# A change to a kernel

A Trainium2 kernel in raw Bass. Each change is traced through the code before it is run; then its result is given, and at the end why.

## The inputs

From the reference program:

~~~python
kernel_name = 'mk_conv_seq_d4_conv_nchw64_r4_4caf64'
~~~

The reference program's inputs, by name, type and shape:

~~~text
x: float32 [8, 16, 64, 64]
L0_conv_gn_w: float32 [16]
L0_conv_gn_b: float32 [16]
L0_conv_gate_w: float32 [16, 16]
L0_conv_gate_b: float32 [16]
L0_conv_upd_w: float32 [16, 16]
L0_conv_upd_b: float32 [16]
L1_conv_w1: float32 [96, 16]
L1_conv_g1: float32 [96]
L1_conv_b1: float32 [96]
L1_conv_m1: float32 [96]
L1_conv_v1: float32 [96]
L1_conv_wd: float32 [96, 1, 3, 3]
L1_conv_g2: float32 [96]
L1_conv_b2: float32 [96]
L1_conv_m2: float32 [96]
L1_conv_v2: float32 [96]
L1_conv_we: float32 [8, 16, 96]
L1_conv_g3: float32 [16]
L1_conv_b3: float32 [16]
L1_conv_m3: float32 [16]
L1_conv_v3: float32 [16]
L1_conv_wr: float32 [8, 16]
L1_conv_br: float32 [8]
L2_conv_w1: float32 [16, 16, 3, 3]
L2_conv_b1: float32 [16]
L2_conv_ow1: float32 [18, 16, 3, 3]
L2_conv_ob1: float32 [18]
L2_conv_g1: float32 [16]
L2_conv_be1: float32 [16]
L2_conv_w2: float32 [16, 16, 3, 3]
L2_conv_b2: float32 [16]
L2_conv_ow2: float32 [18, 16, 3, 3]
L2_conv_ob2: float32 [18]
L2_conv_g2: float32 [16]
L2_conv_be2: float32 [16]
L3_conv_centers1: float32 [16, 144]
L3_conv_gamma1: float32 [16]
L3_conv_beta1: float32 [16]
L3_conv_centers2: float32 [16, 144]
L3_conv_gamma2: float32 [16]
L3_conv_beta2: float32 [16]
~~~

## The kernel

This version passes the check below. Parts that the changes do not touch are left out, as marked.

~~~python
from contextlib import ExitStack
import numpy as np
import concourse.bass as bass
from concourse import mybir
F32 = mybir.dt.float32
I32 = mybir.dt.int32
BF16 = mybir.dt.bfloat16
ALU = mybir.AluOpType
ACT = mybir.ActivationFunctionType
AX = mybir.AxisListType
P = 128
B, C, H, W = 8, 16, 64, 64
N = H * W
CH = 512
NCH = N // CH
PIECE = N // 4
CR = CH // W
HID, NT = 96, B * 96 // P
Q = 32
NG3 = HID // Q
NGRP = B * NG3
E = 8
K = 9
PW = W + 2
PADN = PW * PW
XW = W + 4
XN = XW * XW
BLK = 16
BR = H // BLK
# ... lines 30 to 33 left out
WB = [11, 11, 10]
NU = len(WB)
HALO = 3
XQ = W + 2 * HALO
SLOTS = 4
NB = H // SLOTS
KR = K * SLOTS
ER = KR + 3
TW = 22
SX = W // 2
NM = NB // 2
GR = 2 * SLOTS
MROWS = GR + 2
KP = 16
ZROWS = 12
NCHUNK = NB // 2
# ... lines 50 to 55 stand in the diff
SPAN = REACH + 1
NG = 5
VEC = {}
for name, width in [("gn_w", 1), ("gn_b", 1), ("gate_b", 1), ("upd_b", 1), ("g3", 1), ("b3", 1), ("m3", 1),
# ... lines 60 to 72 left out
CONST = {}
for name, width in [("ident", P), ("same_image", P), ("same_channel", P), ("same_pair", P),
                    ("blkhot", BLK), ("steps", 2 * SPAN + 1), ("rows", BR), ("columns", W), ("ident_q", Q), ("ramp", W),
                    ("minus_q", 1), ("image4", 4), ("limit", 1), ("minus_limit", 1), ("mid", 1)]:
    CONST[name] = (sum(w for _, w in CONST.values()), width)
NCONST = sum(w for _, w in CONST.values())
def constants():
    c = np.zeros((P, NCONST), np.float32)
    p = np.arange(P)
    def put(name, value):
        o, w = CONST[name]
# ... lines 84 to 88 left out
    put("blkhot", p[:, None] % BLK == np.arange(BLK)[None, :])
    put("steps", np.arange(-SPAN, SPAN + 1)[None, :])
    put("rows", BLK * np.arange(BR)[None, :])
# ... lines 92 to 94 left out
    first = np.array(X0)[np.searchsorted(X0, x, side="right") - 1]
    tap = p % KP
    kx = np.where(tap < K, tap % 3 - 1, 0)
    ramp = (x - first)[None, :] + kx[:, None] + HALO - XMID
# ... lines 99 to 107 left out
def build(nc, x, const, entries, vectors, weights, offset_weights, out):
    with ExitStack() as ctx:
# ... lines 110 to 112 left out
        def place(width, at=None):
            if at is None:
                at = taken[0]
# ... lines 116 to 118 left out
        def ap(at, dims, p0=0, pn=P):
            return bass.AP(arena, at + p0 * SIZE, [[SIZE, pn]] + [list(d) for d in dims])
        def cols(at, n, p0=0, pn=P):
            return ap(at, [[1, n]], p0, pn)
        CON = place(NCONST)
        VE = place(NVEC)
        WR = place(NWREP)
        def con(name, i=0, n=None):
            o, w = CONST[name]
            return cols(CON + o + i, w if n is None else n)
# ... lines 129 to 146 left out
        T_HID = [place(N) for _ in range(NT)]
        T_PAD = [place(PADN) for _ in range(4)]
        XIN = place(N)
# ... lines 150 to 157 left out
        YA = G + RING * 3 * GS
        XA = YA + N
        assert T_PAD[0] <= XA and XA + XN <= T_PAD[3]
        SAMP = XA + XN
        SPAR = 2 * GR * K * SX
# ... lines 163 to 171 left out
        RAW = YA
        D1 = SAMP + SPAR
        NATS = 4 * CH
        assert 8 * CH <= SPAR and 2 * NATS <= min(N, SPAR)
        PROJ = T_PAD[3] + PADN - 2 * CH
        xt_d = nc.dram_tensor("columns", [2, XQ, 4, H, C], F32, kind="Internal").ap()
        off_d = nc.dram_tensor("offsets", [2, B * KP, H, W], F32, kind="Internal").ap()
        batch_d = nc.dram_tensor("offsets_by_batch", [B, NB, 2 * INS], F32, kind="Internal").ap()
        flag_d = nc.dram_tensor("reach", [P, 8], F32, kind="Internal").ap()
# ... lines 181 to 188 stand in the diff
            return bass.AP(psum, bank * CH + off, [[8 * CH, P]] + [list(d) for d in dims])
        def sem(name):
            return ctx.enter_context(nc.semaphore(name))
        s_const, s_vec, s_wrep = sem("const_loaded"), sem("vec_loaded"), sem("weights_loaded")
# ... lines 193 to 215 left out
        s_xa = sem("layer_result_in_padded_image")
# ... lines 217 to 219 left out
        s_tp = sem("columns_turned")
        s_xta, s_xtv = sem("columns_copied_by_scalar"), sem("columns_copied_by_vector")
# ... lines 222 to 224 left out
        s_cv, s_cve = sem("offset_products_ready"), sem("offsets_written")
        s_d1 = sem("offsets_bounded")
        s_ds = [sem(f"bounded_offsets_stored_{m}") for m in range(4)]
# ... lines 228 to 237 left out
        s_nrm = sem("normed_relu_ready")
        s_dw3, s_cz = sem("distance_weights_ready"), sem("second_padding_cleared")
        s_sq, s_box = sem("squares_ready"), sem("box_sums_ready")
        s_dp, s_d2, s_dist = sem("distance_products_ready"), sem("squared_distances_ready"), sem("distances_ready")
# ... lines 242 to 249 stand in the diff
            return 0 if t >= 4 and half == 1 else 4
        STAT, MV, GV, NC_ = small(6 * NCH), small(4), small(4), small(4)
        ROUT, ROUTL = small(B * E), small(B * E)
        BN = small(3 * NT)
# ... lines 254 to 277 left out
        FHIT = FKEY + K * BLK
        FATTR = FHIT + K * BLK
        FREACH = FATTR + 6 * K * BLK
        FNUMBER = FREACH + 2 * K * BLK
        FTAP = FNUMBER + K * BLK
        assert FNUMBER + 5 * K * BLK <= IN_AT[2]
        REGION = 2 * CR
# ... lines 285 to 289 left out
        XP3 = D3 + N
        OUT3 = XP3 + 4 * PAIRN
        assert OUT3 + N <= XA
        W_DT = [place(K * P, SAMP), place(K * P, SAMP + K * P)]
        JUNK = SAMP + 2 * K * P
        def xa_rows(ch):
            return ap(XA + (ch * CR + 2) * XW + 2, [[XW, CR], [1, W]])
        def pad_rows(buf, row, col):
            return ap(buf + row * PW + col, [[PW, CR], [1, W]])
        def loaded(eng, at, low, high):
            return eng.value_load(cols(at, 1, 0, 1).bitcast(I32), min_val=low, max_val=high)
        def in_rows(n):
            return ER if n in (0, NB - 1) else KR
        def in_at(n, axis):
            return IN_AT[n % 3] + axis * in_rows(n) * W
        def in_count(L, n):
# ... lines 306 to 311 stand in the diff
            return ZB + (row - 1) % ZROWS * ZROW + blk * 64
        def fresh_rows(n):
            return (0 if n == 0 else SLOTS * n + 1), min(SLOTS * n + SLOTS + 1, H)
        def window_rows(n):
            first, end = fresh_rows(n)
            c = next(c for c, (a, b) in enumerate(CHUNKS) if a <= first < b)
            return c, ((0, 1), (1, end)) if n == 0 else ((first, end),)
        def spread_part(eng, c, a, b, i):
            return eng.tensor_scalar(ap(z_at(a, 0) + i * C, [[64, NBK], [ZROW, b - a], [1, C]]),
                                     ap(ZC + c % 2 * ZCS + (a - CHUNKS[c][0]) * C, [[ZCB, NBK], [C, b - a], [1, C]]),
                                     con("image4", i, 1), None, ALU.mult)
        def row_parts(bank, s, rho, y, rows):
            return ((ap(YA + y * W + WB[0] * s, [[W, rows], [TW, 2], [1, WB[0]]]),
                     ap_ps(bank, [[SX, rows], [WB[0], 2], [1, WB[0]]], rho * SX)),
                    (ap(YA + y * W + 2 * TW + WB[2] * s, [[W, rows], [1, WB[2]]]),
                     ap_ps(bank, [[SX, rows], [1, WB[2]]], rho * SX + 2 * WB[0])))
        UNITS = NB * NU
        @block.sync
        def _(sp):
            for i in range(4):
                sp.dma_start(cols(XIN + i * PIECE, PIECE),
                             x.rearrange("b c h w -> (b c) (h w)")[:, i * PIECE:(i + 1) * PIECE]
                             ).then_inc(s_x[i], 16)
            sp.dma_start(cols(CON, NCONST), const).then_inc(s_const, 16)
            sp.dma_start(cols(VE, NVEC), vectors).then_inc(s_vec, 16)
            sp.dma_start(cols(WR, NWREP), weights).then_inc(s_wrep, 16)
            sp.wait_ge(s_padz, 1)
            for first in (0, W + HALO):
                for r in range(2):
# ... lines 341 to 355 stand in the diff
                    sp.wait_ge(s_u, NB)
                def taps(ky, at, step, row, rows):
                    for axis in range(2):
                        sp.dma_start(bass.AP(batch_d.tensor, (2 * n * ER + axis * in_rows(n)) * W + at,
                                             [[2 * NB * INS, B], [step, 3], [1, rows * W]]),
                                     bass.AP(off_d.tensor, (axis * B * KP + 3 * (ky + 1)) * N + row * W,
                                             [[KP * N, B], [N, 3], [1, rows * W]])).then_inc(s_ar[n % 4], 16)
                for ky in (-1, 0, 1):
                    row = SLOTS * n - ky
                    first, end = max(row, 0), min(row + SLOTS, H)
                    at = 3 * (ky + 1) * SLOTS * W
                    taps(ky, at + (first - row) * W, SLOTS * W, first, end - first)
                    if first > row:
                        taps(ky, at, SLOTS * W, first, 1)
                    if end < row + SLOTS:
                        taps(ky, at + (end - row) * W, SLOTS * W, end - 1, 1)
                if n == 0:
                    taps(-1, KR * W, W, 0, 1)
                if n == NB - 1:
                    taps(1, KR * W, W, H - 1, 1)
            sp.wait_ge(s_c1, NCH * NT)
            sp.dma_start(cols(W_CONV[0], 2 * K * Q), offset_weights[0, :, 0:2 * K * Q]).then_inc(s_wc, 16)
# ... lines 378 to 385 stand in the diff
                store_offsets(L, 2)
                arrange_batch(L, 3)
                store_offsets(L, 3)
                arrange_batch(L, 4)
                sp.wait_ge(s_am, L + 1)
                sp.dma_start(flag_d, cols(FMAX, 8)).then_inc(s_fd, 16)
                for n in range(4, NB):
                    if n + 1 < NB:
                        arrange_batch(L, n + 1)
                sp.wait_ge(s_fd, 16 * (L + 1))
                sp.wait_ge(s_g, UNITS * L + NU * (NB - 2))
                sp.dma_start(cols(FALL, P * 8, 0, 1),
                             flag_d.rearrange("p k -> (p k)").unsqueeze(0)).then_inc(s_fb, 16)
                sp.dma_start(cols(FNUMBER, 5 * K * BLK, 0, 1),
                             entries.rearrange("k q -> (k q)").unsqueeze(0)).then_inc(s_fb, 16)
                if L == 0:
                    sp.dma_start(cols(W_CONV[1], 2 * K * Q + K * 64), offset_weights[1]).then_inc(s_wc, 16)
            for ch in range(NCH):
                sp.wait_ge(s_res, ch + 1)
                sp.dma_start(out.rearrange("b c h w -> (b c) (h w)")[:, ch * CH:(ch + 1) * CH],
                             cols(OUT3 + ch * CH, CH)).then_inc(s_out, 16)
            sp.wait_ge(s_out, 16 * NCH)
        @block.vector
        def _(dve):
            v = nc.vector
            count = [0]
            def link(ins):
                count[0] += 1
                ins.then_inc(s_v, 1)
                dve.wait_ge(s_v, count[0])
            def chunk_stats(src, ch):
                return v.bn_stats(cols(STAT + 6 * ch, 6), cols(src + ch * CH, CH))
            def channel_stats(shift=None):
                link(v.bn_aggr(cols(MV, 2), cols(STAT, 6 * NCH)))
                if shift is not None:
                    link(v.tensor_tensor(cols(MV, 1), cols(MV, 1), shift, ALU.add))
                v.scalar_tensor_tensor(cols(MV + 1, 1), cols(MV, 1), cols(MV, 1), cols(MV + 1, 1), ALU.mult,
                                       ALU.add).then_inc(s_stat, 1)
            def norm_coefficients(n, count_, gamma, beta, shift=None):
# ... lines 425 to 428 left out
                v.tensor_scalar(cols(GV + 2, 1), cols(GV + 2, 1), EPS, None, ALU.add).then_inc(s_var, 1)
# ... lines 430 to 457 left out
            v.tensor_scalar(cols(BV + 2 * NT, 1), vec("v3"), EPS, None, ALU.add).then_inc(s_bn, 1)
# ... lines 459 to 486 left out
            for ch in range(NCH):
# ... lines 488 to 490 left out
                v.scalar_tensor_tensor(cols(T0 + ch * CH, CH), ps(4 + ch % 4, 0, CH), vec("upd_b"),
                                       cols(T3 + ch * CH, CH), ALU.add, ALU.mult).then_inc(s_blend, 1)
# ... lines 493 to 500 left out
            v.tensor_tensor(ap(XIN, [[W, H], [1, W]]), ap(XIN, [[W, H], [1, W]]), ap(T1, [[1, H], [H, W]]),
                            ALU.add).then_inc(s_xsum, 1)
            def clip_hidden(t, half):
                first, end = (0, HALF_ROWS) if half == 0 else (HALF_ROWS, PW)
                dve.wait_ge(s_relu, NCH * t + (5 if half == 0 else NCH))
                part = cols(T_PAD[t % 4] + first * PW, (end - first) * PW)
                v.tensor_scalar(part, part, 6.0, None, ALU.min).then_inc(s_clip, 1)
            def clip_depthwise(t, half):
                dve.wait_ge(s_dwa, 8 * t + 4 * half + 4)
                part = cols(T_HID[t] + half * HALF, HALF)
                v.tensor_scalar(part, part, 6.0, None, ALU.min).then_inc(s_hid, 1)
            def route_and_mix():
                dve.wait_ge(s_xsum, 1)
                link(v.tensor_reduce(cols(XS, 1), cols(XIN, N), AX.X, ALU.add))
                v.tensor_tensor(ap(W_WR, [[E, B], [1, E]]), ap(WR + WREP["wr"][0], [[0, B], [1, E]]),
                                ap(CON + CONST["same_image"][0], [[C, B], [0, E]]), ALU.mult)
                v.tensor_copy(cols(W_XS, P), ap(XS, [[0, P]])).then_inc(s_pool_w, 1)
                dve.wait_ge(s_route, 1)
                v.scalar_tensor_tensor(ap(ROUTL, [[E, B], [1, E]]), ap_ps(0, [[E, B], [1, E]]), 1.0 / N,
                                       ap(VE + VEC["br"][0], [[0, B], [1, E]]), ALU.mult, ALU.add).then_inc(s_rl, 1)
                dve.wait_ge(s_rsig, 1)
                mixed = T_HID[5]
                for g_ in range(NG3):
                    ins = v.tensor_tensor(ap(mixed + g_ * B * E * C, [[E * C, B], [C, E], [1, C]]),
                                          ap(WR + WREP["we"][0] + g_ * E * C, [[0, B], [C, E], [1, C]]),
                                          ap(ROUT, [[E, B], [1, E], [0, C]]), ALU.mult)
                link(ins)
                dve.wait_ge(s_woz, 1)
                for g_ in range(NG3):
                    for odd in range(2):
                        ins = v.tensor_reduce(ap(W_OUT + (NG3 * odd + g_) * Q + odd * C, [[2 * NG3 * Q, B // 2], [1, C]]),
                                              ap(mixed + (g_ * B + odd) * E * C, [[2 * E * C, B // 2], [1, C], [C, E]]),
                                              AX.X, ALU.add)
# ... lines 534 to 545 left out
            v.memset(cols(XA, 2 * XW + 2), 0.0)
            v.memset(ap(XA + 3 * XW - 2, [[XW, H], [1, 4]]), 0.0)
            link(v.memset(cols(XA + (H + 2) * XW + 2, XN - (H + 2) * XW - 2), 0.0))
            for ch in range(NCH):
                dve.wait_ge(s_projn, ch + 1)
# ... lines 551 to 568 stand in the diff
                ins.then_inc(s_red, 1)
                if m == 3:
                    dve.wait_ge(s_red, 4 * (L + 1))
                    v.tensor_reduce(cols(FMAX, 8), ap(FM, [[1, 8], [8, 16]]), AX.X, ALU.max).then_inc(s_am, 1)
            def batch(L, n):
                rows = in_rows(n)
                tx, ty = in_at(n, 0), in_at(n, 1)
                dve.wait_ge(s_u, NB * L + n + 1)
                link(v.tensor_scalar(cols(tx, rows * W), cols(tx, rows * W), 1.0, 1.0, ALU.min, ALU.subtract))
                for u in range(NU):
                    unit = NU * n + u
                    part = lambda at: ap(at + u * TW, [[W, rows], [1, 2 * WB[u]]])
                    term = lambda d: ap(g_at(unit, d), [[TW, rows], [1, 2 * WB[u]]])
                    dve.wait_ge(s_nd, UNITS * L + unit + 1)
                    v.scalar_tensor_tensor(term(0), term(0), 0.0, part(tx), ALU.min, ALU.mult)
                    v.scalar_tensor_tensor(term(1), term(1), 1.0, part(tx), ALU.subtract, ALU.mult)
                    v.scalar_tensor_tensor(term(2), part(ty), 0.0, part(tx), ALU.min, ALU.mult).then_inc(s_g, 1)
# ... lines 586 to 595 left out
            def add_shared_rows(L, j):
                dve.wait_ge(s_yc, NM * L + j + 1)
                for s in range(2):
                    for own, new in row_parts(4 + 2 * (j % 2) + s, s, 0, GR * j - 1, 2):
                        ins = v.tensor_tensor(own, own, new, ALU.add)
# ... lines 601 to 612 left out
            def far_block(L):
# ... lines 614 to 622 left out
                v.scalar_tensor_tensor(every(FKEY, 1), every(FHIT, 1), -float(K * BLK + 1), every(FKEY, 1),
                                       ALU.mult, ALU.add).then_inc(s_fc, 1)
# ... lines 625 to 628 left out
                rows = ap(CON + CONST["rows"][0], [[1, BR], [0, W]])
# ... lines 630 to 639 left out
                v.tensor_tensor(ap(FW, [[C, B], [1, C]]),
                                ap(WR + WREP[f"cw{L}"][0] + kx * C + ky * (3 * C), [[0, B], [1, C]]),
                                ap(CON + CONST["same_image"][0], [[C, B], [0, C]]), ALU.mult).then_inc(s_rw, 1)
# ... lines 643 to 661 left out
                def row_of_neighbours(at_, j, first, end, sign):
# ... lines 663 to 665 left out
                    with dve.Fori(first, end) as i:
                        tent_before_relu(FTX, at_ + BPX, i)
                        at = (blk + ky + j + (1 - SPAN)) * XW + kx + i + (1 - SPAN)
# ... lines 669 to 686 left out
            def far_taps(L):
                dve.wait_ge(s_fb, 32 * (L + 1))
                flat = lambda at: cols(at, K * BLK, 0, 1)
                both = cols(FREACH, 2 * K * BLK, 0, 1)
                for i, axis in enumerate((1, 0)):
                    for h in range(2):
                        ins = v.tensor_reduce(ap(FREACH + i * K * BLK + h * 8, [[BLK, K], [1, 8]], 0, 1),
                                              ap(FALL + (axis * 4 + h * 2) * 128, [[8, K], [1, 8], [128, 2]], 0, 1),
                                              AX.X, ALU.max)
                link(ins)
                link(v.tensor_scalar(flat(FREACH + K * BLK), flat(FREACH + K * BLK), XMID, None, ALU.subtract))
                link(v.tensor_scalar(cols(FATTR, 2 * K * BLK, 0, 1), both, REACH - 2.0, None, ALU.min))
                link(v.scalar_tensor_tensor(both, both, 1.0, cols(FATTR, 2 * K * BLK, 0, 1), ALU.is_gt, ALU.mult))
                link(v.tensor_scalar(both, both, 1.0, None, ALU.add))
                link(v.tensor_tensor(flat(FHIT), flat(FREACH), flat(FREACH + K * BLK), ALU.max))
                link(v.tensor_scalar(flat(FHIT), flat(FHIT), 1.0, None, ALU.is_gt))
                link(v.tensor_reduce(cols(LAST, 1, 0, 1), flat(FHIT), AX.X, ALU.add))
                v.tensor_scalar(flat(FREACH + K * BLK), flat(FREACH + K * BLK), 1.0, None, ALU.add)
# ... lines 705 to 707 left out
                return loaded(dve, COUNT, 0, K * BLK)
# ... lines 709 to 712 left out
            def distance_weights(L):
                o = WR + WREP[f"dt{L}"][0]
                link(v.tensor_scalar(cols(o, K * C), cols(o, K * C), -2.0, None, ALU.mult))
                v.tensor_tensor(ap(W_DT[L], [[P, K], [C, B], [1, C]]), ap(o, [[C, K], [0, B], [1, C]]),
                                ap(CON + CONST["same_image"][0], [[0, K], [C, B], [0, C]]),
                                ALU.mult).then_inc(s_dw3, 1)
                link(v.tensor_tensor_reduce(cols(JUNK, K * C), cols(WR + WREP[f"cn{L}"][0], K * C),
# ... lines 720 to 727 stand in the diff
                    bound_offsets(L, m)
                    reach(L, m)
                for n in range(NB):
                    if n < 2:
                        spread_windows(L, n)
                    batch(L, n)
                    if n == 0:
                        bound_offsets(L, 3)
# ... lines 736 to 752 left out
                for ch in range(NCH):
                    dve.wait_ge(s_nrm, NCH * L + ch + 1)
                    v.tensor_tensor(xa_rows(ch), xa_rows(ch), ap(YA + ch * CH, [[W, CR], [1, W]]),
                                    ALU.add).then_inc(s_xa, 1)
            for L in range(2):
                layer2(L)
            def distance(L):
                dve.wait_ge(s_sq, L + 1)
                if L == 0:
                    sq = lambda dx: ap(SQ3 + XW + 1 + dx, [[XW, PW], [1, W]])
# ... lines 763 to 767 left out
                v.tensor_tensor(hs, hs, sq(2), ALU.add).then_inc(s_box, 1)
                for c in range(2):
                    for i in range(4):
                        dve.wait_ge(s_dp, NCH * L + 4 * c + i + 1)
                        v.tensor_scalar(cols(D3 + (2 * i + c) * CH, CH), ps(4 * c + i, 0, CH), cols(C2 + L, 1), D2_EPS,
                                        ALU.add, ALU.max).then_inc(s_d2, 1)
# ... lines 774 to 778 left out
                v.scalar_tensor_tensor(cols(MV + 1, 1), cols(MV, 1), cols(MV, 1), cols(MV + 1, 1), ALU.mult,
                                       ALU.add).then_inc(s_stat, 1)
# ... lines 781 to 788 left out
            dve.wait_ge(s_xa, 3 * NCH)
# ... lines 790 to 795 left out
            for ch in range(NCH):
                v.scalar_tensor_tensor(ap(D3 + ch * CH, [[W, CR], [1, W]]), ap(D3 + ch * CH, [[W, CR], [1, W]]),
                                       cols(NC_, 1), xa_rows(ch), ALU.mult, ALU.add).then_inc(s_fin, 1)
        @block.scalar
        def _(act):
# ... lines 801 to 811 left out
            for ch in range(NCH):
                act.wait_ge(s_gate, ch + 1)
                a.activation(cols(T1 + ch * CH, CH), ps(ch % 4, 0, CH), ACT.Sigmoid,
                             bias=vec("gate_b")).then_inc(s_g_act, 1)
                a.activation(ap(T2 + ch * CR, [[1, CR], [H, W]]), ap_ps(ch % 4, [[W, CR], [1, W]]), ACT.Sigmoid,
# ... lines 817 to 819 left out
            def hidden(t, chunks):
                if t == 3:
                    act.wait_ge(s_zp, 64)
                for ch in chunks:
                    act.wait_ge(s_c1, NCH * t + ch + 1)
                    a.activation(pad_rows(T_PAD[t % 4], ch * CR + 1, 1), ap_ps(ch % 4, [[W, CR], [1, W]]),
                                 ACT.Relu, bias=cols(BN + NT + t, 1), scale=cols(BN + t, 1)).then_inc(s_relu, 1)
            def depthwise_relu(t, half):
                for i in range(4):
# ... lines 829 to 831 left out
                    a.activation(cols(T_HID[t] + half * HALF + i * CH, CH), ps(dw_bank(t, half) + i, 0, CH), ACT.Relu,
# ... lines 833 to 835 left out
            for t in range(NT):
# ... lines 837 to 842 left out
                if t == 0:
                    act.wait_ge(s_rl, 1)
                    a.activation(cols(ROUT, B * E), cols(ROUTL, B * E), ACT.Sigmoid).then_inc(s_rsig, 1)
            for ch in range(NCH):
                act.wait_ge(s_proj, ch + 1)
                if ch >= 2:
                    act.wait_ge(s_xa, ch - 1)
# ... lines 850 to 865 stand in the diff
                tx = cols(in_at(n, 0), in_rows(n) * W)
                a.activation(tx, tx, ACT.Abs, bias=con("minus_q")).then_inc(s_u, 1)
            def y_terms(L, unit):
                n, u = divmod(unit, NU)
                if unit >= RING:
                    act.wait_ge(s_un, UNITS * L + unit - RING + 1)
                part = ap(in_at(n, 1) + u * TW, [[W, in_rows(n)], [1, 2 * WB[u]]])
                term = lambda d: ap(g_at(unit, d), [[TW, in_rows(n)], [1, 2 * WB[u]]])
                a.activation(term(0), part, ACT.Copy, scale=-1.0)
                a.activation(term(1), part, ACT.Abs).then_inc(s_nd, 1)
            def copy_samples(L, unit):
                n, u = divmod(unit, NU)
                w, bank = WB[u], unit % 2 * 2
# ... lines 879 to 882 left out
                ins = a.activation(ap(SAMP + n // 2 % 2 * SPAR + n % 2 * SLOTS * K * SX + u * WB[0],
                                      [[SR, 2], [SX, KR], [1, w]]),
                                   ap_ps(bank, [[CH, 2], [w, KR], [1, w]]), ACT.Copy)
                if edge:
                    ins = a.activation(ap(SE + u * WB[0], [[3 * SX, 2], [SX, 3], [1, w]]),
                                       ap_ps(bank, [[CH, 2], [w, 3], [1, w]], KR * w), ACT.Copy)
                ins.then_inc(s_se, 1)
            def copy_rows(L, j):
                rho = 1 if j == 0 else 2
                y = GR * j - 1 + rho
                act.wait_ge(s_ct, NM * L + j + 1)
                for s in range(2):
                    for own, new in row_parts(4 + 2 * (j % 2) + s, s, rho, y, min(GR * j + GR + 1, H) - y):
                        ins = a.activation(own, new, ACT.Copy)
# ... lines 897 to 905 stand in the diff
                distances(L, 0)
                for unit in range(RING - 1):
                    y_terms(L, unit)
                copy_offsets(L, 3)
                y_terms(L, RING - 1)
                distances(L, 1)
                act.wait_ge(s_xs[0], 64 * (L + 1))
                act.wait_ge(s_xs[1], 64 * (L + 1))
# ... lines 914 to 920 stand in the diff
                    if unit + RING < UNITS:
                        y_terms(L, unit + RING)
                    if u == NU - 1 and n + 2 < NB:
# ... lines 924 to 932 left out
            for L in range(2):
                if L == 0:
                    act.wait_ge(s_xa, 3 * NCH)
                    a.activation(cols(SQ3, XN), cols(XA, XN), ACT.Square).then_inc(s_sq, 1)
                else:
                    act.wait_ge(s_hp, 2)
                    for j in range(1, 4):
                        ins = a.activation(ap(XP3 + 1, [[PAIRN, 4], [1, W]], Q * j, Q),
                                           psum[Q * j:Q * (j + 1), 4 + j - 1, 0:4 * W].rearrange(
# ... lines 942 to 946 left out
                for c in range(2):
                    for i in range(4):
                        at = D3 + (2 * i + c) * CH
                        act.wait_ge(s_d2, NCH * L + 4 * c + i + 1)
                        a.activation(cols(at, CH), cols(at, CH), ACT.Sqrt).then_inc(s_dist, 1)
# ... lines 952 to 965 left out
        def _(pe):
            t_ = nc.tensor
            def group_sums(n, mask):
                pe.wait_ge(s_stat, n + 1)
                t_.matmul(ps(0, 0, 2), con(mask), cols(MV, 2), start=True, stop=True).then_inc(s_grp, 1)
# ... lines 971 to 996 left out
            def route():
                pe.wait_ge(s_pool_w, 1)
                pe.wait_ge(s_relu, NCH * 2 + 5)
                t_.matmul(ps(0, 0, B * E), cols(W_XS, P), cols(W_WR, B * E), start=True, stop=True).then_inc(s_route, 1)
                pe.wait_ge(s_rl, 1)
            def depthwise(t, half):
# ... lines 1003 to 1010 left out
                for k in range(K):
                    for i in range(4):
                        for j in range(4):
                            row = (4 * half + j) * CR + k // 3
                            ins = t_.matmul(ps_q(j, dw_bank(t, half) + i), cols(W_DIAG + (t * K + k) * Q, Q, Q * i, Q),
                                            ap(T_PAD[t % 4] + row * PW + k % 3, [[PW, CR], [1, W]], Q * i, Q),
# ... lines 1017 to 1019 left out
            def project(half):
                for m in range(2 * NG3):
                    for j in range(4):
                        for pair in range(4):
                            n = 2 * NG3 * pair + m
                            t, i = divmod(n, 4)
                            ins = t_.matmul(ps_q(pair, 4 * (1 - half) + j), cols(W_OUT + n * Q, Q, Q * j, Q),
# ... lines 1027 to 1040 left out
            pe.wait_ge(s_wo, 1)
            for half in range(2):
                pe.wait_ge(s_hid, 2 * NT - 1 + half)
                project(half)
# ... lines 1045 to 1060 stand in the diff
                def turn_columns(g_):
                    for r in range(4 * g_, 4 * g_ + 4):
                        for half in range(2):
                            ins = t_.matmul(ps_t(half, g_, r % 4 * P, P), cols(XA + (half * H // 2 + r + 2) * XW + 2, W),
                                            con("ident"), start=True, stop=True)
                    ins.then_inc(s_tp, 1)
                def sample(unit):
                    n, u = divmod(unit, NU)
                    w, bank = WB[u], unit % 2 * 2
# ... lines 1070 to 1074 left out
                    rows_ = [p for p in range(SLOTS * n - 1, SLOTS * n + SLOTS + 1) if 0 <= p < H]
                    for p in rows_:
                        first = max(p - 1 - SLOTS * n, 0)
                        d0 = first - (p - 1 - SLOTS * n)
                        many = min(p + 1 - SLOTS * n, SLOTS - 1) - first + 1
                        for s in range(2):
                            for r in range(2):
                                window = cols(z_at(p, 2 * u + s), 64, 64 * r, 64)
                                ins = t_.matmul(ps_t(s, bank + r, first * K * w, many * K * w), window,
                                                ap(g_at(unit, d0) + first * TW + s * w,
                                                   [[GS + TW, many], [SLOTS * TW, K], [1, w]], 64 * r, 64),
                                                start=(p == rows_[0]), stop=(p == rows_[-1]), skip_group_check=True)
                                if (n, p) in ((0, 0), (NB - 1, H - 1)):
                                    ins = t_.matmul(ps_t(s, bank + r, KR * w, 3 * w), window,
# ... lines 1089 to 1092 left out
                def contract(j):
# ... lines 1094 to 1098 left out
                    for k in range(K):
                        for r in range(2):
                            for s in range(2):
                                bank = 4 + 2 * (j % 2) + s
                                weights_ = cols(W_S64[L] + k * 64, 64, 64 * s, 64)
                                ins = t_.matmul(ps_t(r, bank, (2 - k // 3) * SX, GR * SX), weights_,
                                                ap(SAMP + j % 2 * SPAR + r * SR + k * SX, [[K * SX, GR], [1, SX]],
                                                   64 * s, 64),
                                                start=(k == 0), stop=(k == K - 1), skip_group_check=True)
                                if (j, k // 3) in ((0, 0), (NM - 1, 2)):
                                    ins = t_.matmul(ps_t(r, bank, (1 if j == 0 else GR) * SX, SX), weights_,
                                                    cols(SE + (r * 3 + k % 3) * SX, SX, 64 * s, 64),
# ... lines 1111 to 1121 stand in the diff
                convolve(1)
# ... lines 1123 to 1131 stand in the diff
                    n, u = divmod(unit, NU)
                    if u == 0 and n % 2 == 0 and n >= 2:
                        contract(n // 2 - 1)
                contract(NM - 1)
                def far_block():
                    pe.wait_ge(s_rw, pe.snap(far_done) + 1)
                    pe.reg_add(far_done, far_done, 1)
                    blk = loaded(pe, ENTRY + 3, 0, BLK - 1)
                    for ax in range(2):
                        axis = 1 - ax
                        for t in range(K):
                            t_.matmul(ps(0, ax * BPX, BPX), cols(FCONV + (axis * K + t) * P, P),
                                      ap(XA + (t // 3 + 1) * XW + t % 3 + 1 + blk * XW, [[BLK * XW, BR], [1, W]]),
                                      start=(ax == 0 and t == 0), stop=False, skip_group_check=True)
                        ins = t_.matmul(ps(0, ax * BPX, BPX), cols(FSEL, P),
                                        ap(OBQ + 2 * axis + L, [[0, BPX]]), start=False, stop=(ax == 1),
# ... lines 1148 to 1150 left out
                    t_.matmul(ps(1, 0, BPX), cols(FW, P), cols(FACC, BPX), start=True, stop=True).then_inc(s_rp, 1)
                pe.wait_ge(s_any, L + 1)
                many = loaded(pe, COUNT, 0, K * BLK)
# ... lines 1154 to 1157 left out
            def move_borders():
                pe.wait_ge(s_x3, 4)
                for row, step, at in ((REGION, 1, 0), (1, -1, 4 * W)):
                    for j in range(4):
                        if 0 <= j + step < 4:
                            ins = t_.matmul(psum[Q * (j + step):Q * (j + step + 1), 4 + j, at:at + 4 * W],
                                            cols(CON + CONST["ident"][0] + Q * j, Q, Q * j, Q),
# ... lines 1165 to 1167 left out
            def distances(L):
# ... lines 1169 to 1174 left out
                for c in range(2):
                    for k in range(K):
                        for i in range(4):
                            for j in range(4):
                                at = image(CR * c + k // 3, i, j)
                                at = bass.AP(at.tensor, at.offset + k % 3, at.ap)
                                t_.matmul(ps_q(j, 4 * c + i), cols(W_DT[L] + k * P + Q * i, Q, Q * i, Q), at,
# ... lines 1182 to 1184 left out
                    for ky in range(3):
                        for i in range(4):
                            for j in range(4):
                                ins = t_.matmul(ps_q(j, 4 * c + i),
                                                cols(CON + CONST["same_image"][0] + Q * i, Q, Q * i, Q),
                                                sums(CR * c + ky, i, j), start=False, stop=(ky == 2))
                            if ky == 2:
                                ins.then_inc(s_dp, 1)
            for L in range(2):
                pe.wait_ge(s_dw3, L + 1)
                if L == 0:
                    pe.wait_ge(s_xa, 3 * NCH)
# ... lines 1197 to 1204 left out
        def _(pool):
            g = nc.gpsimd
            for buf in T_PAD[:3]:
                g.memset(cols(buf, PADN), 0.0)
            g.memset(cols(T_PAD[3], PADN), 0.0).then_inc(s_padz, 1)
# ... lines 1210 to 1218 stand in the diff
                                             [[4 * H * C, W], [H * C, 4], [1, (end - first) * C]]),
                                     ap(XT + r * 4 * H // 2 * C + first * C, [[H // 2 * C, 4], [1, (end - first) * C]],
                                        64 * half, 64)).then_inc(s_xs[part], 16)
            def load_windows(L, c):
# ... lines 1223 to 1226 left out
                first, end = CHUNKS[c]
                for r in range(2):
                    for blk, many in ((0, NBK - 1), (NBK - 1, 1)):
                        g.dma_start(ap(ZC + c % 2 * ZCS + blk * ZCB, [[ZCB, many], [1, (end - first) * C]], 64 * r, 64),
                                     bass.AP(xt_d.tensor, ((r * XQ + X0[blk]) * 4 * H + first) * C,
                                             [[H * C, 4 * QW], [X0[1] * 4 * H * C, many], [1, (end - first) * C]])
                                     ).then_inc(s_zc[c % 2], 16)
            def load_batch(L, n):
                pool.wait_ge(s_ar[n % 4], arranged(L, n))
                if n >= 3:
                    pool.wait_ge(s_g, UNITS * L + NU * (n - 2))
                for half in range(2):
                    for r in range(2):
                        g.dma_start(cols(in_at(n, 0), 2 * in_rows(n) * W, 64 * r + 32 * half, 32),
                                    bass.AP(batch_d.tensor, 2 * (4 * r * NB + n) * INS,
                                            [[0, QW // 2], [2 * NB * INS, 4], [1, 2 * in_rows(n) * W]])
                                    ).then_inc(s_in[n % 3], 16)
            pool.wait_ge(s_zp, 64)
            for L in range(2):
                store_columns(L, 0)
# ... lines 1247 to 1254 stand in the diff
                    if n >= 3 and n % 2 == 1 and n // 2 + 1 < NCHUNK:
                        load_windows(L, n // 2 + 1)
            pool.wait_ge(s_xa, 3 * NCH)
            g.memset(ap(XP3, [[PW, 4 * RP], [PW - 1, 2]]), 0.0)
            g.memset(ap(XP3 + 1, [[PAIRN, 4], [(RP - 1) * PW, 2], [1, W]]), 0.0).then_inc(s_cz, 1)
def layout(i):
# ... lines 1261 to 1270 left out
    per_channel = lambda a: np.tile(f(a), B)
# ... lines 1272 to 1278 left out
    by_tile = lambda a: np.tile(f(a), (B,) + (1,) * (f(a).ndim - 1)).reshape(NT, P, -1).transpose(1, 0, 2)
# ... lines 1280 to 1285 left out
    for n in (0, 1):
        ob = np.zeros((2, 2, 2, KP), np.float32)
# ... lines 1288 to 1302 left out
        for axis in range(2):
# ... lines 1304 to 1325 left out
~~~

## The check

Each version is built for the chip and then run in the instruction-level simulator with its race detector on. The run must end, and the outputs must be finite and agree with the reference within bounds. A version can fail by a data race, a semaphore race, a deadlock, NaN or inf, wrong values, a read of memory that it has not written, or a refusal by the build. The simulator fills memory that was never written with NaN and refuses most reads of bytes that still belong to an earlier tile.

## Change 1, to the kernel above

~~~diff
--- before.py
+++ after.py
@@ -50,6 +50,7 @@
 CHUNKS = [(8 * c + 1 if c else 0, min(8 * c + 9, H)) for c in range(NCHUNK)]
 CHUNK_ROWS = 9
 XLIM, YLIM, XMID = 1.5, 1.0, 0.5
+FIRST = 5
 EPS = 1e-5
 D2_EPS = 1e-12
 REACH = 67
@@ -181,8 +182,8 @@
         psum = ctx.enter_context(nc.psum_tensor("psum", [P, 8, CH], F32))
         def ps(bank, off, n, pn=P):
             return psum[0:pn, bank, off:off + n]
-        def ps_q(quadrant, bank):
-            return psum[quadrant * Q:(quadrant + 1) * Q, bank, 0:CH]
+        def ps_q(quadrant, bank, off=0, n=CH):
+            return psum[quadrant * Q:(quadrant + 1) * Q, bank, off:off + n]
         def ps_t(half, bank, off, n):
             return psum[half * 64:(half + 1) * 64, bank, off:off + n]
         def ap_ps(bank, dims, off=0):
@@ -242,8 +243,8 @@
         s_hp, s_ha, s_hv = sem("border_rows_moved"), sem("borders_by_scalar"), sem("borders_by_vector")
         s_x3, s_fin, s_res = sem("second_input_ready"), sem("final_sums_ready"), sem("results_ready")
         block = ctx.enter_context(nc.Block())
-        def conv_bank(m):
-            return 4 if m % 2 == 0 else 0
+        def conv_bank(m, first=0):
+            return 0 if m % 2 == 0 and m + first > 0 else 4
         HALF = N // 2
         HALF_ROWS = H // 2 + 2
         def dw_bank(t, half):
@@ -306,6 +307,10 @@
             return 64 * ((NB + 2 - n % 3) // 3 * L + n // 3 + 1)
         def arranged(L, n):
             return 32 * ((14 if n % 4 in (0, 3) else 12) * L + 3 * (n // 4 + 1) + (2 if n % 4 == 0 or n == NB - 1 else 0))
+        def written(L, m, end=CR):
+            return 20 * L + 4 * m + (8 if m or end == CR else 4)
+        def stored(L, m):
+            return (64 if m else 96) * (L + 1)
         def g_at(unit, d):
             return G + (unit % RING * 3 + d) * GS
         def z_at(row, blk):
@@ -341,15 +346,18 @@
                     sp.dma_start(bass.AP(xt_d.tensor, (r * XQ + first) * 4 * H * C, [[H * C, 4 * HALO], [1, H * C]]),
                                  cols(T_PAD[3], H * C, 0, 4 * HALO)).then_inc(s_zp, 16)
             def store_offsets(L, m):
-                sp.wait_ge(s_d1, 4 * L + m + 1)
+                sp.wait_ge(s_d1, 5 * L + m + 2)
+                for h in range(2):
+                    store_rows(m, h, FIRST if m == h == 0 else 0, CR)
+            def store_rows(m, h, first, end):
                 for axis in range(2):
-                    for h in range(2):
-                        sp.dma_start(bass.AP(off_d.tensor, axis * B * KP * N + (2 * m + h) * CH,
-                                             [[N, 2 * KP], [2 * KP * N, 4], [1, CH]]),
-                                     ap(D1 + m % 2 * NATS, [[CH, 4], [1, CH]], 64 * axis + Q * h, Q)
-                                     ).then_inc(s_ds[m], 16)
+                    sp.dma_start(bass.AP(off_d.tensor, axis * B * KP * N + (2 * m + h) * CH + first * W,
+                                         [[N, 2 * KP], [2 * KP * N, 4], [1, (end - first) * W]]),
+                                 ap(D1 + m % 2 * NATS + first * W, [[CH, 4], [1, (end - first) * W]],
+                                    64 * axis + Q * h, Q)).then_inc(s_ds[m], 16)
             def arrange_batch(L, n):
-                sp.wait_ge(s_ds[min(SLOTS * n + SLOTS, H - 1) // BLK], 64 * (L + 1))
+                m = min(SLOTS * n + SLOTS, H - 1) // BLK
+                sp.wait_ge(s_ds[m], stored(L, m) if n else 96 * L + 32)
                 if n >= 4:
                     sp.wait_ge(s_u, NB * L + n - 3)
                 elif L == 1:
@@ -378,8 +386,10 @@
             sp.wait_ge(s_proj, NCH)
             sp.dma_start(cols(W_S64[0], K * 64), offset_weights[0, :, 2 * K * Q:]).then_inc(s_ws, 16)
             for L in range(2):
+                sp.wait_ge(s_d1, 5 * L + 1)
+                store_rows(0, 0, 0, FIRST)
+                arrange_batch(L, 0)
                 store_offsets(L, 0)
-                arrange_batch(L, 0)
                 arrange_batch(L, 1)
                 arrange_batch(L, 2)
                 store_offsets(L, 1)
@@ -551,18 +561,18 @@
                 v.tensor_tensor(xa_rows(ch), ap(PROJ + (ch % 2) * CH, [[W, CR], [1, W]]),
                                 ap(XIN + ch * CH, [[W, CR], [1, W]]), ALU.add).then_inc(s_xa, 1)
             def copy_columns(L, g_):
-                dve.wait_ge(s_tp, 8 * L + g_ + 1)
+                dve.wait_ge(s_tp, 8 * L + (g_ + 4) % 8 + 1)
                 v.tensor_copy(ap(XT + 4 * g_ * C, [[C, 4], [H // 2 * C, B], [1, C]]),
                               ap_ps(g_, [[P, 4], [C, B], [1, C]])).then_inc(s_xtv, 1)
-            def bound_offsets(L, m):
-                dve.wait_ge(s_cve, 16 * L + 4 * m + 4)
+            def bound_offsets(L, m, first=0, end=CR):
+                dve.wait_ge(s_cve, written(L, m, end))
                 if m >= 2:
-                    dve.wait_ge(s_ds[m - 2], 64 * (L + 1))
-                raw, d1 = RAW + m % 2 * NATS, D1 + m % 2 * NATS
-                link(v.tensor_scalar(cols(d1, NATS), cols(raw, NATS), con("minus_limit"), con("limit"), ALU.max,
-                                     ALU.min))
-                v.tensor_tensor(ap(d1, [[W, 4 * 8], [1, W]], 0, 64), ap(d1, [[W, 4 * 8], [1, W]], 0, 64),
-                                ap(CON + CONST["ramp"][0], [[0, 4 * 8], [1, W]], 0, 64), ALU.add).then_inc(s_d1, 1)
+                    dve.wait_ge(s_ds[m - 2], stored(L, m - 2))
+                rows = lambda at, pn: ap(at + m % 2 * NATS + first * W, [[CH, 4], [W, end - first], [1, W]], 0, pn)
+                link(v.tensor_scalar(rows(D1, P), rows(RAW, P), con("minus_limit"), con("limit"), ALU.max, ALU.min))
+                v.tensor_tensor(rows(D1, 64), rows(D1, 64),
+                                ap(CON + CONST["ramp"][0], [[0, 4], [0, end - first], [1, W]], 0, 64),
+                                ALU.add).then_inc(s_d1, 1)
             def reach(L, m):
                 ins = v.tensor_reduce(cols(FM + m * 32, 32), ap(RAW + m % 2 * NATS, [[W, 32], [1, W]]), AX.X, ALU.max,
                                       apply_absolute_value=True)
@@ -720,8 +730,9 @@
                                             cols(WR + WREP[f"cn{L}"][0], K * C), 1.0, 0.0, ALU.mult, ALU.add,
                                             cols(C2 + L, 1)))
             def layer2(L):
-                bound_offsets(L, 0)
-                for g_ in (1, 3, 5, 7):
+                bound_offsets(L, 0, 0, FIRST)
+                bound_offsets(L, 0, FIRST, CR)
+                for g_ in (5, 7, 1, 3):
                     copy_columns(L, g_)
                 reach(L, 0)
                 for m in (1, 2):
@@ -850,16 +861,17 @@
                 a.activation(cols(PROJ + (ch % 2) * CH, CH), ps((ch + 4) % 8, 0, CH), ACT.Identity, bias=cols(B3, 1),
                              scale=cols(S3, 1)).then_inc(s_projn, 1)
             def copy_columns(L, g_):
-                act.wait_ge(s_tp, 8 * L + g_ + 1)
+                act.wait_ge(s_tp, 8 * L + (g_ + 4) % 8 + 1)
                 a.activation(ap(XT + 4 * g_ * C, [[C, 4], [H // 2 * C, B], [1, C]]),
                              ap_ps(g_, [[P, 4], [C, B], [1, C]]), ACT.Copy).then_inc(s_xta, 1)
-            def copy_offsets(L, m):
+            def copy_offsets(L, m, first=0, end=CR):
                 if m >= 2:
                     act.wait_ge(s_red, 4 * L + m - 1)
-                    act.wait_ge(s_d1, 4 * L + m - 1)
+                    act.wait_ge(s_d1, 5 * L + m)
+                at, n = first * W, (end - first) * W
                 for i in range(4):
-                    act.wait_ge(s_cv, 16 * L + 4 * m + i + 1)
-                    a.activation(cols(RAW + m % 2 * NATS + i * CH, CH), ps(conv_bank(m) + i, 0, CH), ACT.Identity,
+                    act.wait_ge(s_cv, written(L, m, end) - 3 + i)
+                    a.activation(cols(RAW + m % 2 * NATS + i * CH + at, n), ps(conv_bank(m, first) + i, at, n), ACT.Identity,
                                  bias=cols(OB + L, 1)).then_inc(s_cve, 1)
             def distances(L, n):
                 act.wait_ge(s_in[n % 3], in_count(L, n))
@@ -897,9 +909,9 @@
                 ins.then_inc(s_yc, 1)
             act.wait_ge(s_ob, 1)
             for L in range(2):
-                act.wait_ge(s_xa, NCH * (L + 1))
-                copy_offsets(L, 0)
-                for g_ in (0, 2, 4, 6):
+                copy_offsets(L, 0, 0, FIRST)
+                copy_offsets(L, 0, FIRST, CR)
+                for g_ in (4, 6, 0, 2):
                     copy_columns(L, g_)
                 copy_offsets(L, 1)
                 copy_offsets(L, 2)
@@ -914,7 +926,7 @@
                 for unit in range(UNITS):
                     if unit == 2 * NU:
                         for m in range(4):
-                            act.wait_ge(s_ds[m], 64 * (L + 1))
+                            act.wait_ge(s_ds[m], stored(L, m))
                         act.wait_ge(s_red, 4 * (L + 1))
                     copy_samples(L, unit)
                     n, u = divmod(unit, NU)
@@ -1045,16 +1057,16 @@
             far_done = pe.alloc_register("far_done_by_tensor")
             pe.reg_mov(far_done, 0)
             for L in range(2):
-                def convolve(m):
+                def convolve(m, first=0, end=CR):
                     pe.wait_ge(s_xa, NCH * L + max(min(2 * m + 3, NCH), 4))
                     for t in range(K):
                         for i in range(4):
                             for axis in range(2):
                                 for h in range(2):
-                                    ins = t_.matmul(ps_q(2 * axis + h, conv_bank(m) + i),
+                                    ins = t_.matmul(ps_q(2 * axis + h, conv_bank(m, first) + i, first * W, (end - first) * W),
                                                     cols(W_CONV[L] + (axis * K + t) * Q, Q, Q * i, Q),
-                                                    ap(XA + (BLK * m + 8 * h + t // 3 + 1) * XW + t % 3 + 1,
-                                                       [[XW, CR], [1, W]], Q * i, Q),
+                                                    ap(XA + (BLK * m + 8 * h + first + t // 3 + 1) * XW + t % 3 + 1,
+                                                       [[XW, end - first], [1, W]], Q * i, Q),
                                                     start=(t == 0), stop=(t == K - 1))
                             if t == K - 1:
                                 ins.then_inc(s_cv, 1)
@@ -1111,11 +1123,12 @@
                                                     start=False, stop=(k == K - 1), skip_group_check=True)
                     ins.then_inc(s_ct, 1)
                 pe.wait_ge(s_wc, 16 * (L + 1))
-                convolve(0)
+                convolve(0, 0, FIRST)
                 pe.wait_ge(s_xa, NCH * (L + 1))
-                for g_ in range(8):
-                    if g_ == 4:
-                        pe.wait_ge(s_cve, 16 * L + 4)
+                convolve(0, FIRST, CR)
+                for g_ in (4, 5, 6, 7, 0, 1, 2, 3):
+                    if g_ % 4 == 0:
+                        pe.wait_ge(s_cve, written(L, 0, FIRST if g_ else CR))
                     turn_columns(g_)
                 pe.wait_ge(s_xta, 4 * L + 2)
                 pe.wait_ge(s_xtv, 4 * L + 2)
@@ -1123,9 +1136,9 @@
                 pe.wait_ge(s_xta, 4 * L + 4)
                 pe.wait_ge(s_xtv, 4 * L + 4)
                 convolve(2)
-                pe.wait_ge(s_cve, 16 * L + 8)
+                pe.wait_ge(s_cve, written(L, 1))
                 convolve(3)
-                pe.wait_ge(s_cve, 16 * (L + 1))
+                pe.wait_ge(s_cve, written(L, 3))
                 pe.wait_ge(s_ws, 16)
                 for unit in range(UNITS):
                     sample(unit)
@@ -1210,9 +1223,8 @@
             g.memset(cols(W_OUT, NGRP * Q), 0.0).then_inc(s_woz, 1)
             def store_columns(L, part):
                 first, end = ((0, 20), (20, 32))[part]
-                groups = (3, 2) if part == 0 else (4, 4)
-                pool.wait_ge(s_xta, 4 * L + groups[0])
-                pool.wait_ge(s_xtv, 4 * L + groups[1])
+                pool.wait_ge(s_xta, 4 * L + 4)
+                pool.wait_ge(s_xtv, 4 * L + 4)
                 for half in range(2):
                     for r in range(2):
                         g.dma_start(bass.AP(xt_d.tensor, ((r * XQ + HALO) * 4 * H + half * H // 2 + first) * C,
@@ -1247,8 +1259,8 @@
                 store_columns(L, 1)
                 load_windows(L, 0)
                 load_batch(L, 0)
+                load_batch(L, 1)
                 load_windows(L, 1)
-                load_batch(L, 1)
                 for n in range(NB):
                     if n >= 2:
                         load_batch(L, n)
~~~

### Trace

1. Hunks in order.
- `FIRST = 5`: rows in an early slice of offset chunk 0.
- `ps_q(..., off, n)`: a column slice of a bank.
- `conv_bank(m, first)`: (0,0) gives 4; (0,5) gives 0; m=1 gives 4; m=2 gives 0; m=3 gives 4. Before, m=0 gave 4, m=1 gave 0, m=2 gave 4, m=3 gave 0.
- `written`, `stored`: new targets for `s_cv`/`s_cve` and `s_ds`.
- `store_offsets`/`store_rows`: DMAs D1 to `off_d`; `arrange_batch` moves ahead for n=0.
- Vector: `bound_offsets` by rows, `s_d1` now 5 per layer; column groups 5, 7, 1, 3.
- Scalar: `copy_offsets` by rows, the `s_xa` wait removed, groups 4, 6, 0, 2.
- Tensor: split `convolve(0)`, groups turned in order 4..7, 0..3.
- Pool: `store_columns` waits for 4 and 4; `load_batch(L, 1)` precedes `load_windows(L, 1)`.

2. `s_cv` and `s_cve` counts. Convolutions run (0,0..5), (0,5..8), 1, 2, 3, each adding 4, so 20 per layer. `written(0,0,5)` = 4, `written(0,0)` = 8, `written(0,1)` = 12, m=2 gives 16, m=3 gives 20. The scalar waits `written - 3 + i`, that is 1..4, 5..8, 9..12. The PE's final `written(L, 3)` is 20L+20. The counts close.

3. `s_d1`. Increments per layer: early slice 1, rest 2, m=1 3, m=2 4, m=3 5. `store_offsets` waits 5L+m+2: m=0 gives 2, m=3 gives 5. The early store waits 5L+1. `copy_offsets` for m=2 waits 5L+2, the end of chunk 0's bound; for m=3 it waits 5L+3. These match RAW reuse, with `s_red` 4L+m-1 guarding `reach`.

4. `s_ds`. `store_rows(0,0,0,5)` issues 2 DMAs, 32. `store_offsets(0)` issues h=0 rows 5..8 and h=1 rows 0..8, 4 DMAs, 64. Total 96 for m=0 and 64 otherwise, as `stored` says. Can the wait `96 * L + 32` in `arrange_batch(L, 0)` be met by other increments? At that point the SP has issued only the early two DMAs of this layer, and the scalar waited for all earlier stores at unit 6 of the previous layer. The 32 therefore means both landed. Later waits of 96 are at the full sum.

5. Does batch 0 read only the early rows? With n=0, m = min(4,63)//16 = 0. ky=-1: row 1, rows 1..4; ky=0: rows 0..3; ky=1: row -1, so rows 0..2 plus row 0 repeated. The extra `taps(-1, KR * W, W, 0, 1)` reads row 0. The greatest row is 4, and FIRST = 5 covers 0..4. Are all KP taps and both axes stored? `[[N, 2 * KP], [2 * KP * N, 4], [1, ...]]` against partitions 64*axis+32*h, 32 of them, and 4 blocks at step CH: same form as before. It closes. Batches 1 and 2 reach rows 8 and 12 and wait 96(L+1).

6. At L=1, do the early stores overwrite `off_d` under reads of layer 0's arrange DMAs? The early store waits `s_d1` 6, which follows the vector's layer 1 start, after `s_nrm` of layer 0, after all batches' loads. Those loads waited on `s_ar`, hence arrange reads finished. The SP's `elif L == 1` branch has its line in the omitted stretch shown as `sp.wait_ge(s_u, NB)`; it holds `batch_d` reuse for arrange(1,0). Its layer 0 condition was met long before, so no deadlock.

7. `s_ar` targets. `arranged(L, 0)` = 32*(14L+3+2) = 160 for n=0: 3 ky by 2 axes = 6, plus one extra row at ky=1 (2), plus taps(-1) (2) = 10 DMAs, 160. Unchanged. Semaphore n % 4 distinct for 0..3.

8. PSUM banks by PE writes. `convolve(0,0,5)`: banks 4..7, columns 0..319. `convolve(0,5,8)`: banks 0..3, columns 320..511. The start flag clears a bank's quadrant bits; the two slices are in different banks, so accumulations do not interfere. `copy_offsets` reads `conv_bank(0, first)` with `at = first*W`, the same columns.
Turned groups: `copy_columns` reads `ap_ps(g_, ...)`, bank g_. Groups 4..7 go to banks 4..7 after `s_cve` >= `written(L,0,FIRST)` = 20L+4 (the early copies read). Groups 0..3 wait for 20L+8, the rest copied. For `g_ = 4` the condition `FIRST if g_ else CR` picks FIRST; for `g_ = 0`, CR. Good.

9. `s_tp` target `8 * L + (g_ + 4) % 8 + 1`: g 4 gives 1, 5 gives 2, 7 gives 4, 0 gives 5, 3 gives 8. Order of turning 4,5,6,7,0..3 agrees.
Next, `convolve(1)` uses banks 4..7 after `s_xta` 4L+2 and `s_xtv` 4L+2. Scalar's first two are 4, 6; vector's first two are 5, 7. So banks 4..7 are read out. `convolve(2)` uses banks 0..3 after 4L+4 each: groups 0,2 and 1,3 out. `convolve(3)` uses 4..7 after `written(L,1)` = 20L+12, chunk 1 copied. Closed.

10. After the convolutions, `sample` uses banks 0..3 (`unit % 2 * 2`, r) and `contract` 4..7. The wait 20L+20 covers all copies, since the scalar increments in order and completes FIFO. Closed.

11. Deadlock across engines at the layer's start. Scalar: early copies, rest copies, groups 4, 6, 0, 2, `copy_offsets` 1. PE: early convolve, then `s_xa`, rest convolve, wait 20L+4, groups 4..7, wait 20L+8, groups 0..3, then 4L+2. Vector: bound early (`written` 4), bound rest (8), groups 5, 7, 1, 3. No wait points forward. Scalar `copy_offsets` 2 needs `s_red` 4L+1 (`reach(0)`, after the copies) and `s_d1` 5L+2. `bound_offsets(2)` needs `s_ds[0]` = 96(L+1), which needs SP through arrange(0) and `store_offsets(0)`. SP arrange(1,0) depends only on the previous layer. Fine.

12. The scalar's removed `s_xa >= NCH*(L+1)` wait. What did it protect? RAW = YA, and YA lies before XA; T_PAD buffers overlap: `T_PAD[0] <= XA`. In layer 0 the scalar would write RAW and XT after `s_cv` 1. RAW was possibly read by `PROJ` (elsewhere, at T_PAD[3] end) or by projection/T_HID. The early convolve waits `max(min(3, 8), 4)` = 4: only four chunks of `xa`. So the scalar's early copy may begin writing RAW (YA, 4*CH wide, i rows 0..4) while the vector still adds chunks 4..7 of `xa`.
In layer 0 the scalar's own preceding work is the `projn` loop, which waits for `s_proj` of all 8 chunks, and so for the projection matmuls of both halves, so T_HID and T_PAD users are done on the PE. The vector's remaining accesses are to PROJ, XIN and XA. RAW at YA is N wide and XA = YA + N, so it is disjoint from XA. PROJ is at the end of T_PAD[3], with XA + XN <= T_PAD[3] and PROJ at least PADN - 1024 beyond. XIN is a separate place before YA.
In layer 1, the vector computes `xa_rows(ch) += ap(YA + ch * CH)` for ch 0..7 with `s_xa`. RAW = YA: the scalar's early copy to RAW in layer 1 writes `YA + i * 512 + 0..319`, i = 0..3, that is YA chunks 0..3, for m=0. The vector has finished chunks 0..3 when `s_xa` = NCH*2 - 4 ... the PE's wait is `NCH * L + 4` = 12, whereas the layer-1 inputs count `s_xa` from 8: 8+4 = 12, meaning chunks 0..3 done. Those four chunks are exactly `NATS` = 2048 elements, so the early slice overwrites only chunks already read. Rest and m=1 (chunks 4..7) follow `pe.wait_ge(s_xa, NCH * (L + 1))`. The removed wait is replaced.

13. Does the early convolve read only rows that exist? h=0 reads image rows -1..5, h=1 rows 7..13, which lie in chunks 0 and 1 or the padding, under `s_xa` 4. Banks 4..7 in layer 0 were last used by `project(0)` and read for ch 0..3 by the scalar; `s_xa` 4 implies `s_projn` 4. Banks 0..3 wait for all eight. In layer 1 the normed chunks follow all samples, contractions and far blocks.

14. Interleaved accesses in D1: the second bound writes columns 320..511 of each block while the early store reads 0..319, disjoint. `bound_offsets(L, 2)` waits for `stored(L, 0)` = 96(L+1), so no reader remains. The bound's patterns have three free dimensions, the same rank as the `mixed` product; the broadcast ramp input has step 0 twice, only on a source. `reach(L, 0)` runs after the second bound, whose `s_cve` 8 covers all of RAW chunk 0.

15. Pool: groups 4 and 4 cover every turned group before either part, needed since groups 0..3 come last. `load_batch(L, 1)` waits `s_ar[1]`, fed by SP after `store_offsets(L, 0)`; nothing there waits for windows. `load_windows`' waits and the IN_AT placement are left out, but that load stays behind `store_columns` and `load_windows(L, 0)` as printed. The scalar's `distances(L, 0)` needs `s_in[0]`, still issued ahead of it.

16. Weighing: every count, bank hand-over and row range traced closes. The riskiest new access is the scalar's early write into RAW in layer 1 with its `s_xa` wait gone; `convolve`'s `pe.wait_ge(s_xa, NCH * L + max(min(2 * m + 3, NCH), 4))` closes it through `s_cv`, because RAW's half is chunks 0..3. The residual risk is in unseen placements. The forecast is a pass.

Verdict before the run: it passes the check (chance of passing: 87 in 100).

### Result

The version passed the check. It also gave the right result on a Trainium2 chip.

## Why change 1 passed

A near version failed with a data race:

~~~text
PsumBankConflict: PSUM bank conflict (core 0): Activation READ(psum) and the earlier PE WRITE(psum) both use PSUM bank 4, partitions 0-31, and nothing orders them: the earlier instruction is PE instruction #2131 and engine Activation is only synchronized with PE instructions through #2118.
Prior Instruction I-6178 :  PE Matmult wait:S[layer_result_in_padded_image]>=4 out=[dt.float32@psum_set+2368:[[4096, 32], [1, 192]]] in=[dt.float32@arena_set+33118:[[53200, 32], [68, 3], [1, 64]], dt.float32@arena_set+3163:[[53200, 32], [1, 32]]] start_tensor_calc=True stop_tensor_calc=False tile_size=(32, 32) tile_position=(0, 0) 
[cut]
~~~

From that version to this one (the hunks that bear on the fault; 5 others are left out):

~~~diff
--- before.py
+++ after.py
@@ -244,6 +244,6 @@
         s_x3, s_fin, s_res = sem("second_input_ready"), sem("final_sums_ready"), sem("results_ready")
         block = ctx.enter_context(nc.Block())
-        def conv_bank(m):
-            return 4 if m % 2 == 0 else 0
+        def conv_bank(m, first=0):
+            return 0 if m % 2 == 0 and m + first > 0 else 4
         HALF = N // 2
         HALF_ROWS = H // 2 + 2
@@ -872,5 +872,5 @@
                 for i in range(4):
                     act.wait_ge(s_cv, written(L, m, end) - 3 + i)
-                    a.activation(cols(RAW + m % 2 * NATS + i * CH + at, n), ps(conv_bank(m) + i, at, n), ACT.Identity,
+                    a.activation(cols(RAW + m % 2 * NATS + i * CH + at, n), ps(conv_bank(m, first) + i, at, n), ACT.Identity,
                                  bias=cols(OB + L, 1)).then_inc(s_cve, 1)
             def distances(L, n):
@@ -1064,5 +1064,5 @@
                             for axis in range(2):
                                 for h in range(2):
-                                    ins = t_.matmul(ps_q(2 * axis + h, conv_bank(m) + i, first * W, (end - first) * W),
+                                    ins = t_.matmul(ps_q(2 * axis + h, conv_bank(m, first) + i, first * W, (end - first) * W),
                                                     cols(W_CONV[L] + (axis * K + t) * Q, Q, Q * i, Q),
                                                     ap(XA + (BLK * m + 8 * h + first + t // 3 + 1) * XW + t % 3 + 1,
@@ -1125,9 +1125,9 @@
                 pe.wait_ge(s_wc, 16 * (L + 1))
                 convolve(0, 0, FIRST)
+                pe.wait_ge(s_xa, NCH * (L + 1))
                 convolve(0, FIRST, CR)
-                pe.wait_ge(s_xa, NCH * (L + 1))
-                for g_ in range(8):
-                    if g_ == 4:
-                        pe.wait_ge(s_cve, written(L, 0))
+                for g_ in (4, 5, 6, 7, 0, 1, 2, 3):
+                    if g_ % 4 == 0:
+                        pe.wait_ge(s_cve, written(L, 0, FIRST if g_ else CR))
                     turn_columns(g_)
                 pe.wait_ge(s_xta, 4 * L + 2)
~~~

The easiest place to break is the split of chunk 0: the tensor engine starts the remaining rows while the scalar engine is still copying out the first five. Now `return 0 if m % 2 == 0 and m + first > 0 else 4` puts the early slice in banks 4 to 7 and the rest in banks 0 to 3. `copy_offsets` passes the same `first`, so each copy reads the matching bank.

In the near version `conv_bank(0)` gave 4 for both slices. The reported write starts at 2368 = 4 × 512 + 320 and is 192 = 3 × 64 columns wide: the rest of chunk 0 in bank 4, partitions 0-31. Its printed wait, `S[layer_result_in_padded_image]>=4`, orders nothing with the scalar copies. The read is likely the early copy, columns 0 to 319; the message omits its columns. Disjoint columns do not help: the Trainium skill's PSUM page makes the unit bank × 32-partition quadrant, and the message agrees.

Using banks 0 to 3 adds a duty. `project(1)` filled them, so `pe.wait_ge(s_xa, NCH * (L + 1))` now precedes the second slice. The turned groups swap order, and their waits `written(L, 0, FIRST if g_ else CR)` free banks 4 to 7 first, then banks 0 to 3.

The trace in hindsight. The forecast was right. Steps 8, 9 and 13 decided it: slices in separate banks, copies from matching banks, and all eight `s_xa` increments before banks 0 to 3 are reused. Step 8 credited the separate banks only with keeping accumulations apart; their decisive effect is keeping the scalar read and the tensor write out of one bank.

Step 12 is false at "XIN is a separate place before YA": `XIN = place(N)` follows the `T_PAD` list, while `XA + XN <= T_PAD[3]` and `XA = YA + N` put YA below `T_PAD[3]`, so XIN lies after YA. They stay disjoint.

Step 11 is false at "SP arrange(1,0) depends only on the previous layer": its wait `96 * L + 32` on `s_ds[0]` also needs layer 1's own early stores, as step 4 says. The SP issues those two DMAs just before it, so there is still no deadlock.

Step 15 left `load_windows` waits and `IN_AT` placement open; the pass settles them for the simulator, and the chip run gave the right result.

To carry over. When one accumulation is split so that one engine drains the first part while the tensor engine writes the second, check that the parts use different PSUM banks (or quadrants), since disjoint columns do not separate them. Then check that the newly used bank's previous readers are waited for.
